# A change to a kernel

A Trainium2 kernel in raw Bass. Each change is traced through the code before it is run; then its result is given, and at the end why.

## The kernel

This version passes the check below. Parts that the changes do not touch are left out, as marked.

~~~python
import concourse.bass as bass
from concourse import mybir
from contextlib import ExitStack
F32 = mybir.dt.float32
BF16 = mybir.dt.bfloat16
F16 = mybir.dt.float16
I32 = mybir.dt.int32
ALU = mybir.AluOpType
ACT = mybir.ActivationFunctionType
AX = mybir.AxisListType
REDUCE_MAX = bass.bass_isa.ReduceOp.max
REDUCE_ADD = bass.bass_isa.ReduceOp.add
P = 128
# ... lines 14 to 16 left out
WINDOWS = 50
NODES_PAD = WINDOWS * P
NOWHERE = NODES_PAD
TILES = -(-EDGES // P)
# ... lines 21 to 32 left out
CARRY = -(-TILES // P)
ALL_WINDOWS = WINDOWS + CARRY
TABLE_ROWS = NODES_PAD + 2 * P
PAIR_BATCH = 8
PAIR_BATCHES = -(-TILES // PAIR_BATCH)
PAIR_TILES = PAIR_BATCH * PAIR_BATCHES
BLOCK = P * WINDOWS * P
# ... lines 40 to 50 left out
class Memory:
    def __init__(self, nc, ctx):
        def sb(name, shape, dtype=F32):
            return ctx.enter_context(nc.sbuf_tensor(name, shape, dtype))
        self.nc = nc
        self.ctx = ctx
        self.early = ExitStack()
        self.turn = ctx.enter_context(nc.semaphore("turn"))
        self.projection = sems(nc, ctx, *("project_" + s for s in (
            "transposed", "copied", "summed", "sums_free", "prepared")))
# ... lines 61 to 79 left out
        self.carry_same = sb("carry_same", [P, CARRY, P])
        self.carry_row = sb("carry_row", [P, CARRY], I32)
        self.carry_dst = sb("carry_dst", [P, CARRY], I32)
# ... lines 83 to 95 left out
        self.blocks = nc.dram_tensor("blocks", [(ALL_WINDOWS * BLOCK + PAIR_TILES * P) // P, P], BF16).ap()
        self.carried1 = nc.dram_tensor("carried1", [TABLE_ROWS, 2 * D + 2], F32).ap()
        self.carried2 = nc.dram_tensor("carried2", [TABLE_ROWS, D + 2], F32).ap()
        self.key_rows = nc.dram_tensor("key_rows", [CARRY * P, P], I32).ap()
        self.carry_rows = nc.dram_tensor("carry_rows", [1, CARRY * P], I32).ap()
        self.sums1 = nc.dram_tensor("sums1", [NODES_PAD, 2 * D + 2], F32).ap()
        self.sums2 = nc.dram_tensor("sums2", [NODES_PAD, D + 2], F32).ap()
        self.b_rows = nc.dram_tensor("b_rows", [NODES_PAD, 2 * D], F32).ap()
    def hold(self, ctx, name, nodes=False, acc=False):
        if nodes:
            self.nodes = ctx.enter_context(self.nc.sbuf_tensor(name + "_nodes", [P, WINDOWS, 2 * D], F32))
        if acc:
            self.acc = ctx.enter_context(self.nc.sbuf_tensor(name + "_acc", [P, WINDOWS, 2 * D + 2], F32))
def sems(nc, ctx, *names):
    return [ctx.enter_context(nc.semaphore(n)) for n in names]
def by_window(rows):
# ... lines 112 to 124 stand in the diff
    first, end = asked[0] * STEPS, (asked[-1] + 1) * STEPS
    regs = [eng.alloc_register(f"{name}{u}") for u in range(first, end)]
    start = group * ROW + first
    if not isinstance(group, int):
        start = mem.nc.s_assert_within(start, 0, GROUPS_MAX * ROW - len(regs), skip_runtime_bounds_check_because=(
            "a group is at most the one after the last, and there are GROUPS_MAX - 2 at most"))
    eng.load(regs, mem.steps[0:1, bass.ds(start, len(regs))])
    values = [eng.snap(r, donate=True, min_val=0, max_val=limits[u]) for u, r in zip(range(first, end), regs)]
    return [values[k * STEPS - first:(k + 1) * STEPS - first] for k in range(asked[0], asked[-1] + 1)]
def groups_if_wide(eng, mem):
    return eng.value_load(mem.passes[0:1, 0:1], min_val=0, max_val=GROUPS), 0
# ... lines 136 to 142 stand in the diff
        def sb(name, shape, dtype=F32):
            return ctx.enter_context(nc.sbuf_tensor(name, shape, dtype))
        dst_i = sb("dst_i", [P, TILES_PAD], I32)
        lane_i = sb("lane_i", [P, 1], I32)
        column_i = sb("column_i", [P, P], I32)
        base_i = sb("base_i", [P, WINDOWS], I32)
        tile_i = sb("tile_i", [P, TILE_ROWS], I32)
        step_i = sb("step_i", [P, STEP_COLUMNS], I32)
        tile_dst = sb("tile_dst", [P, TILE_ROWS, P], I32)
        tile_src = sb("tile_src", [P, TILE_ROWS, P], I32)
        tile_key = sb("tile_key", [P, TILE_ROWS, P], I32)
        v_in = sb("v_in", [P, WINDOWS])
        tile_no = sb("tile_no", [P, TILE_ROWS])
        lowest = sb("lowest", [P, TILE_ROWS])
# ... lines 157 to 178 left out
        with nc.Block() as block:
            @block.sync
            def _(sp):
# ... lines 182 to 186 left out
                sp.dma_start(mem.agg[:], a["L0_gnn_agg_weight"].broadcast_to([P, 1])).then_inc(nodes_in, 16)
                for dst, name in ((mem.w0, "L0_W"), (mem.w2, "L2_W"), (mem.w3, "L3_W")):
                    sp.dma_start(dst[:], a[name]).then_inc(nodes_in, 16)
                for j, name in enumerate(("homo", "hete", "self")):
                    sp.dma_start(mem.w1[:, j, :], a["L1_W_" + name]).then_inc(nodes_in, 16)
                    sp.dma_start(mem.b1[:, j, :], a["L1_b_" + name].broadcast_to([P, D])).then_inc(nodes_in, 16)
                for dst, name in ((mem.b0, "L0_b"), (mem.b2, "L2_b"), (mem.b3, "L3_b")):
                    sp.dma_start(dst[:], a[name].broadcast_to(list(dst.shape))).then_inc(nodes_in, 16)
# ... lines 195 to 201 left out
                sp.wait_ge(rows_stored, 16 * (3 + CARRY))
                for c in range(CARRY):
# ... lines 204 to 206 left out
                sp.wait_ge(stored, 16 * (2 + CARRY))
            @block.scalar
            def _(act):
                act.wait_ge(zeros_made, 1)
                for w in range(ZEROED_EARLY):
                    zero_window(act, mem, w).then_inc(mem.zeroed, 16)
                whole = PAIR_TILES // P
                rest = PAIR_TILES - whole * P
                act.dma_start(tile_src[:, 0:whole, :], a["src_rows"][0:whole * P, :].rearrange("(c p) e -> p c e", p=P)
                              ).then_inc(sources_in, 16)
                act.dma_start(tile_src[0:rest, whole, :], a["src_rows"][whole * P:PAIR_TILES, :]).then_inc(sources_in, 16)
                act.wait_ge(tiles_in, 32)
                act.dma_start(mem.carry_rows[:, 0:1], tile_dst[P - 1:P, CARRY - 1, P - 1:P]).then_inc(rows_stored, 16)
                for c in range(CARRY):
                    rows = min(P, CARRY * P - 1 - P * c)
                    act.dma_start(mem.carry_rows[:, P * c + 1:P * c + 1 + rows].rearrange("o p -> p o"), tile_dst[0:rows, c, P - 1:P]
                                  ).then_inc(rows_stored, 16)
                act.wait_ge(keys_made, 1)
# ... lines 225 to 231 stand in the diff
                pool.iota(base_i[:], [[P, WINDOWS]], base=0, channel_multiplier=0)
                pool.iota(tile_i[:], [[P, TILE_ROWS]], base=0, channel_multiplier=1)
                pool.iota(step_i[:], [[1, STEP_COLUMNS]], base=-STEPS,
                          channel_multiplier=GROUPS_PER_PARTITION * STEPS).then_inc(const_made, 1)
                pool.wait_ge(edges_ready, 1)
                pool.partition_all_reduce(over_all[:], first_last[:], P, REDUCE_MAX).then_inc(all_reduced, 1)
            @block.vector
            def _(dve):
                done = [0]
                def link_op(ins):
                    done[0] += 1
                    ins.then_inc(link, 1)
                    dve.wait_ge(link, done[0])
# ... lines 245 to 257 left out
                base = mem.window_base[:].unsqueeze(2).broadcast_to(shape)
                nc.vector.tensor_tensor(low_side[:], base, lowest[:].unsqueeze(1).broadcast_to(shape), ALU.subtract)
                link_op(nc.vector.tensor_tensor(high_side[:], highest[:].unsqueeze(1).broadcast_to(shape), base, ALU.subtract))
                link_op(nc.vector.tensor_scalar(high_side[:], high_side[:], 0.0, None, ALU.is_ge))
                link_op(nc.vector.scalar_tensor_tensor(low_side[:], low_side[:], float(1 - P), high_side[:],
                                                       ALU.is_ge, ALU.mult))
                tiles = tile_no[:].unsqueeze(1).broadcast_to(shape)
# ... lines 265 to 284 left out
                rest = slice(0, PAIR_TILES - whole * P)
# ... lines 286 to 292 left out
                link_op(nc.vector.tensor_scalar(ended_at[:], ended_at[:], float(PAIR_BATCH - 1), None, ALU.add))
# ... lines 294 to 304 left out
                link_op(nc.vector.tensor_scalar(jump[:, 0:WINDOWS - 1], jump[:, 0:WINDOWS - 1], float(TILE_CODE), 1.0,
                                                ALU.mult, ALU.add))
                link_op(nc.vector.tensor_scalar(code[:], step_f[:], count[:, 0:1], float(TILE_CODE),
                                                ALU.add, ALU.mult))
                for w in range(WINDOWS - 1):
                    link_op(nc.vector.tensor_scalar(part[:], step_f[:], ended[:, w:w + 1], jump[:, w:w + 1],
                                                    ALU.is_ge, ALU.mult))
# ... lines 312 to 314 left out
                link_op(nc.vector.tensor_scalar(part[:], step_f[:], total, float(TILE_CODE * EMPTY_TILE + WINDOWS - 1),
                                                ALU.is_ge, ALU.mult))
# ... lines 317 to 325 left out
                link_op(nc.vector.tensor_scalar(small[:, 0:1], mem.narrow[:], -float(GROUPS), float(GROUPS),
# ... lines 327 to 330 left out
                nc.vector.tensor_copy(mem.shift[:], small[:, 2:4].unsqueeze(1).broadcast_to([P, WINDOWS, 2]))
def phase_project(nc, mem, name, sources, products, width, finish, prepare=None):
    with ExitStack() as ctx:
        def ps(tag, shape):
            return [ctx.enter_context(nc.psum_tensor(f"{name}_{tag}{s}", shape, F32)) for s in range(2)]
        turned, sums = ps("turned", [P, len(sources), P]), ps("sums", [P, width])
        transposed, copied, summed, sums_free, prepared = mem.projection
        before = WINDOWS * mem.projections
        mem.projections += 1
        call = mem.projections
        with nc.Block() as block:
            @block.tensor
            def _(pe):
                def turn(w):
                    if w >= 2:
                        pe.wait_ge(copied, before + w - 1)
                    for j, source in enumerate(sources):
                        last = nc.tensor.transpose(turned[w % 2][:, j, :], source[:, w, :], mem.ident[:])
                    last.then_inc(transposed, 1)
                def multiply(w):
# ... lines 351 to 353 left out
                    for k, (j, weight) in enumerate(products):
                        last = nc.tensor.matmul(sums[w % 2][:], mem.xt[:, w % 2, j, :], weight,
                                                start=(k == 0), stop=(k == len(products) - 1))
                    last.then_inc(summed, 1)
# ... lines 358 to 364 left out
            def _(act):
                for w in range(WINDOWS):
                    act.wait_ge(transposed, before + w + 1)
                    if w >= 2:
                        act.wait_ge(summed, before + w - 1)
                    nc.scalar.activation(mem.xt[:, w % 2, 0:len(sources), :], turned[w % 2][:],
                                         ACT.Copy).then_inc(copied, 1)
            @block.vector
            def _(dve):
# ... lines 374 to 376 left out
                for w in range(WINDOWS):
                    dve.wait_ge(summed, before + w + 1)
                    finish(dve, w, sums[w % 2]).then_inc(sums_free, 1)
CHUNK = 10
def phase_norm(nc, mem, name, before, store, load=None):
    chunks = [slice(c, c + CHUNK) for c in range(0, WINDOWS, CHUNK)]
    with ExitStack() as ctx:
        total = ctx.enter_context(nc.sbuf_tensor(f"{name}_total", [P, WINDOWS], F32))
        mean = ctx.enter_context(nc.sbuf_tensor(f"{name}_mean", [P, WINDOWS], F32))
        square = ctx.enter_context(nc.sbuf_tensor(f"{name}_square", [P, WINDOWS], F32))
        var = ctx.enter_context(nc.sbuf_tensor(f"{name}_var", [P, WINDOWS], F32))
        sigma = ctx.enter_context(nc.sbuf_tensor(f"{name}_sigma", [P, WINDOWS], F32))
        scale = ctx.enter_context(nc.sbuf_tensor(f"{name}_scale", [P, WINDOWS], F32))
# ... lines 390 to 396 left out
        shape = [P, CHUNK, D]
        with nc.Block() as block:
            @block.vector
            def _(dve):
                for n, c in enumerate(chunks):
# ... lines 402 to 407 left out
                    nc.vector.tensor_tensor(mem.x[:, c, :], mem.x[:, c, :],
                                            mean[:, c].unsqueeze(2).broadcast_to(shape),
                                            ALU.subtract).then_inc(centred, 1)
                for n, c in enumerate(chunks):
# ... lines 412 to 420 left out
                for c in chunks:
                    nc.vector.tensor_tensor(mem.x[:, c, :], mem.x[:, c, :],
                                            scale[:, c].unsqueeze(2).broadcast_to(shape),
                                            ALU.mult).then_inc(normed, 1)
            @block.scalar
            def _(act):
                for n, c in enumerate(chunks):
# ... lines 428 to 432 left out
            def _(sp):
# ... lines 434 to 437 left out
                for n, c in enumerate(chunks):
# ... lines 439 to 468 left out
def phase_blocks(nc, mem, pieces):
    with ExitStack() as ctx:
        def sb(name, shape, dtype=F32):
            return ctx.enter_context(nc.sbuf_tensor("b0_" + name, shape, dtype))
        ident = sb("ident", [P, P], BF16)
        first_seen = sb("first_seen", [P, P])
        keys = sb("keys", [P, 2, PAIR_BATCH, P], I32)
        same = sb("same", [P, 2, PAIR_BATCH, P])
        count = sb("count", [P, PAIR_TILES])
        value = sb("value", [P, PAIR_TILES], BF16)
        place = sb("place", [P, PAIR_TILES], I32)
        spare = sb("spare", [P, PAIR_TILES], I32)
        before = sb("before", [P, PAIR_TILES], I32)
        row_f = count
        part_f = sb("part_f", [P, PAIR_TILES])
        part_i = sb("part_i", [P, PAIR_TILES], I32)
        later = sb("later", [P, 2, PAIR_BATCH], I32)
        message = sb("message", [P, 2, PART, D])
# ... lines 487 to 493 stand in the diff
            nc, ctx, *("b0_" + n for n in (
                "before_in", "made", "link", "counted", "built", "turned_made", "turned_copied",
                "summed", "added")))
# ... lines 497 to 503 stand in the diff
        stored = sems(nc, ctx, "m0_stored0", "m0_stored1")
        x_ps, message_ps = [sums_ps[k][:, 0, :] for k in range(2)], [sums_ps[k][:, 0, :] for k in range(2, 4)]
        with nc.Block() as block:
            @block.sync
            def _(sp):
                sp.dma_start(before[:], mem.carry_rows[:, 0:PAIR_TILES].broadcast_to([P, PAIR_TILES])
                             ).then_inc(before_in, 16)
                for n in range(WINDOWS // PART):
                    sp.wait_ge(message_made, PART * (n + 1))
                    sp.dma_start(by_window(mem.message_rows[n * PART * P:(n + 1) * PART * P, :]), message[:, n % 2]
                                 ).then_inc(stored[n % 2], 16)
                for b in range(PAIR_BATCHES):
                    if b >= 2:
                        sp.wait_ge(counted, b - 1)
                    sp.dma_start(keys[:, b % 2].rearrange("p t e -> p (t e)"),
                                 mem.key_rows[b * PAIR_BATCH:(b + 1) * PAIR_BATCH].rearrange("(o t) e -> o (t e)", o=1)
                                 .broadcast_to([P, P * PAIR_BATCH])
                                 ).then_inc(keys_in[b % 2], 16)
            @block.vector
            def _(dve):
                done = 0
                def linked(ins):
                    nonlocal done
                    ins.then_inc(link, 1)
                    done += 1
                    dve.wait_ge(link, done)
                nc.vector.tensor_copy(ident[:], mem.ident[:])
                linked(nc.vector.tensor_scalar(first_seen[:], mem.column[:], mem.lane[:], LATER, ALU.is_lt, ALU.mult))
                nc.vector.tensor_scalar(first_seen[:], first_seen[:], 1.0, None, ALU.add)
                cols = slice(0, PAIR_TILES)
                dst, src = mem.dst_f[:, cols], mem.src_i[:, cols]
                dve.wait_ge(made, 1)
                linked(nc.vector.tensor_copy(row_f[:], part_i[:]))
                dve.wait_ge(before_in, 16)
                linked(nc.vector.tensor_tensor(row_f[:], row_f[:], dst, ALU.subtract))
# ... lines 539 to 544 stand in the diff
                linked(nc.vector.scalar_tensor_tensor(row_f[:], place[:], float(P), part_i[:], ALU.mult, ALU.add))
                linked(nc.vector.tensor_scalar(part_i[:], src, 7, None, ALU.logical_shift_right))
                linked(nc.vector.scalar_tensor_tensor(place[:], row_f[:], float(WINDOWS), part_i[:], ALU.mult, ALU.add))
                linked(nc.vector.tensor_scalar(place[:], place[:], 7, None, ALU.logical_shift_left))
                linked(nc.vector.tensor_scalar(before[:], before[:], P - 1, None, ALU.bitwise_and))
                linked(nc.vector.tensor_tensor(place[:], place[:], before[:], ALU.bitwise_or))
                linked(nc.vector.tensor_tensor(spare[:], spare[:], place[:], ALU.bitwise_xor))
                linked(nc.vector.tensor_scalar(mem.b0[:], mem.b0[:], mem.agg[:], None, ALU.mult))
                def copy_turned(w):
                    dve.wait_ge(x_turned, w + 1)
                    if w >= 2:
                        dve.wait_ge(message_summed, w - 1)
                    nc.vector.tensor_copy(mem.xt[:, w % 2, 0, :], x_ps[w % 2]).then_inc(x_copied, 1)
                copy_turned(0)
                for n in range(WINDOWS // PART):
# ... lines 560 to 569 left out
                    c = slice(n * PART, n * PART + PART)
                    done = split_pieces(nc, dve, [pieces[:, c, k, :] for k in range(PIECES)], message[:, n % 2], rest[:, 0:PART, :],
                                        link, done)
                for b in range(PAIR_BATCHES):
                    dve.wait_ge(keys_in[b % 2], 16 * (b // 2 + 1))
                    c = slice(PAIR_BATCH * b, PAIR_BATCH * b + PAIR_BATCH)
                    shape = [P, PAIR_BATCH, P]
                    linked(nc.vector.tensor_tensor(keys[:, b % 2], keys[:, b % 2],
                                                   mem.key[:, c].unsqueeze(2).broadcast_to(shape), ALU.bitwise_xor))
                    linked(nc.vector.scalar_tensor_tensor(same[:, b % 2], keys[:, b % 2], 0.0,
                                                          first_seen[:].unsqueeze(1).broadcast_to(shape),
                                                          ALU.is_equal, ALU.mult))
                    linked(nc.vector.tensor_reduce(count[:, c], same[:, b % 2], AX.X, ALU.add))
                    nc.vector.tensor_copy(value[:, c], count[:, c])
                    linked(nc.vector.tensor_scalar(later[:, b % 2, :], count[:, c], LATER - 0.5, -1.0,
                                                   ALU.is_gt, ALU.mult))
                    linked(nc.vector.tensor_tensor(later[:, b % 2, :], later[:, b % 2, :], spare[:, c], ALU.bitwise_and))
                    nc.vector.tensor_tensor(place[:, c], place[:, c], later[:, b % 2, :],
                                            ALU.bitwise_xor).then_inc(counted, 1)
                dve.wait_ge(carried_in, 16 * CARRY)
                done = split_pieces(nc, dve, [pieces[:, WINDOWS:ALL_WINDOWS, k, :] for k in range(PIECES)],
                                    carried[:], rest[:, 0:CARRY, :], link, done)
                dve.sem_inc(message_made, 1)
                for j, w in enumerate(order):
                    for c in range(SUMS):
                        k = slice(SUM * c, min(SUM * c + SUM, WINDOWS))
                        n = SUMS * j + c
                        dve.wait_ge(summed, n + 1)
# ... lines 598 to 602 left out
            def _(pool):
                pool.iota(spare[:], [[P, PAIR_TILES]], base=ALL_WINDOWS * BLOCK, channel_multiplier=1)
# ... lines 605 to 607 left out
                for c in range(CARRY):
# ... lines 609 to 611 left out
                pool.wait_ge(mem.zeroed, 16 * ALL_WINDOWS)
                for b in range(PAIR_BATCHES):
                    pool.wait_ge(counted, b + 1)
                    for t in range(PAIR_BATCH * b, min(PAIR_BATCH * (b + 1), TILES)):
                        pool.indirect_dma_start(flat, bass.IndirectOffsetOnAxis(ap=place[:, t:t + 1], axis=0),
                                                value[:, t:t + 1], None).then_inc(placed[b % 4], 16)
                    if b >= 2:
                        pool.wait_ge(placed[(b - 2) % 4], 16 * PAIR_BATCH * ((b - 2) // 4 + 1))
                        pool.sem_inc(built, 1)
                for b in range(PAIR_BATCHES - 2, PAIR_BATCHES):
                    tiles = PAIR_BATCH * (b // 4 + 1) - (PAIR_TILES - TILES if b == PAIR_BATCHES - 1 else 0)
                    pool.wait_ge(placed[b % 4], 16 * tiles)
                    pool.sem_inc(built, 1)
            @block.scalar
            def _(act):
                for w in range(ZEROED_EARLY, ALL_WINDOWS):
                    zero_window(act, mem, w).then_inc(mem.zeroed, 16)
                def load(j):
                    w = order[j]
# ... lines 631 to 637 stand in the diff
                load(0)
                load(1)
                for j in range(ALL_WINDOWS):
                    if j >= 2:
                        act.wait_ge(summed, SUMS * (j - 1))
                    for c in range(TURNS):
                        n = TURNS * j + c
                        k = slice(TURN * c, min(TURN * c + TURN, WINDOWS))
                        act.wait_ge(turned_made, n + 1)
                        nc.scalar.activation(turned[:, j % 2, k, :], turned_ps[n % 2][:, 0:k.stop - k.start, :],
                                             ACT.Copy).then_inc(turned_copied, 1)
                    if j + 2 < ALL_WINDOWS:
                        load(j + 2)
            @block.tensor
            def _(pe):
                def turn(j):
                    pe.wait_ge(blocks_in[j % 2], 16 * (j // 2 + 1))
                    for c in range(TURNS):
# ... lines 656 to 658 left out
                        for i, k in enumerate(range(TURN * c, min(TURN * c + TURN, WINDOWS))):
                            last = nc.tensor.transpose(turned_ps[n % 2][:, i, :], blocks[:, j % 2, k, :], ident[:])
                        last.then_inc(turned_made, 1)
                def multiply(j):
                    w = order[j]
                    if w == WINDOWS:
                        pe.wait_ge(message_made, WINDOWS + 1)
                    for c in range(SUMS):
# ... lines 667 to 671 left out
                        for i, k in enumerate(blocks_of):
                            for e in range(PIECES):
                                last = nc.tensor.matmul(sums_ps[n % SUM_BANKS][:, i, :], turned[:, j % 2, k, :],
                                                        pieces[:, w, e, :], start=(e == 0), stop=(e == PIECES - 1))
                        last.then_inc(summed, 1)
# ... lines 677 to 694 left out
                for j in range(1, ALL_WINDOWS):
                    turn(j)
                    multiply(j - 1)
                multiply(ALL_WINDOWS - 1)
# ... lines 699 to 710 left out
BLOCK_SLOTS = 3
TOGETHER = 3
LAG = CARRY + BLOCK_SLOTS
LOW = 2048.0
def phase_dense(nc, mem, name, pieces, width, table, out_rows, prepare, beside=None):
    with ExitStack() as ctx:
        def sb(tag, shape, dtype=F32):
            return ctx.enter_context(nc.sbuf_tensor(f"{name}_{tag}", shape, dtype))
        count, columns = pieces.shape[2], pieces.shape[3]
        low = columns > width
        blocks = sb("blocks", [P, BLOCK_SLOTS, WINDOWS, P], BF16)
        carried = sb("carried", [P, CARRY, width])
        rows = sb("rows", [P, ROW_SLOTS, width])
        sums_ps = [ctx.enter_context(nc.psum_tensor(f"{name}_sums_ps{k}", [P, columns], F32)) for k in range(SUM_SLOTS)]
        joined_ps = [ctx.enter_context(nc.psum_tensor(f"{name}_joined_ps{k}", [P, width], F32)) for k in range(2)]
        (prepared, summed, high_copied, copied, joined_made, joined_copied, scattered, stored) = sems(
            nc, ctx, *(f"{name}_{s}" for s in (
                "prepared", "summed", "high_copied", "copied", "joined_made", "joined_copied", "scattered", "stored")))
        blocks_in = sems(nc, ctx, *(f"{name}_blocks_in{k}" for k in range(BLOCK_SLOTS)))
        rows_in = sems(nc, ctx, *(f"{name}_rows_in{k}" for k in range(ROW_SLOTS)))
        order = list(range(WINDOWS, ALL_WINDOWS)) + list(range(WINDOWS))
        with nc.Block() as block:
            @block.sync
            def _(sp):
                def load_rows(w):
                    if w == 0:
                        sp.wait_ge(scattered, 16 * CARRY)
                    if w >= ROW_SLOTS:
                        sp.wait_ge(stored, 16 * (w - ROW_SLOTS + 1))
                    sp.dma_start(rows[:, w % ROW_SLOTS, :], table[w * P:w * P + P, :]).then_inc(rows_in[w % ROW_SLOTS], 16)
                def store_rows(w):
                    sp.wait_ge(copied, CARRY + w + 1)
                    sp.dma_start(out_rows[w * P:w * P + P, :], rows[:, w % ROW_SLOTS, :]).then_inc(stored, 16)
# ... lines 744 to 750 stand in the diff
                        store_rows(j - LAG - 1)
                for w in range(ALL_WINDOWS - LAG, WINDOWS):
                    load_rows(w)
# ... lines 754 to 761 stand in the diff
                for c in range(CARRY):
                    dve.wait_ge(summed, c + 1)
                    sums = sums_ps[c % SUM_SLOTS]
                    last = nc.vector.tensor_copy(carried[:, c, :], sums[:, 0:width])
                    if low:
                        last.then_inc(high_copied, 1)
                        dve.wait_ge(high_copied, c + 1)
                        last = nc.vector.scalar_tensor_tensor(carried[:, c, 0:D], sums[:, width:columns], 1.0 / LOW,
                                                              carried[:, c, 0:D], ALU.mult, ALU.add)
                    last.then_inc(copied, 1)
                for c in range(CARRY):
                    dve.wait_ge(joined_made, c + 1)
                    nc.vector.tensor_copy(carried[:, c, :], joined_ps[c % 2][:]).then_inc(joined_copied, 1)
                for w in range(WINDOWS):
                    dve.wait_ge(summed, CARRY + w + 1)
                    dve.wait_ge(rows_in[w % ROW_SLOTS], 16 * (w // ROW_SLOTS + 1))
                    row, sums = rows[:, w % ROW_SLOTS, :], sums_ps[(CARRY + w) % SUM_SLOTS]
                    last = nc.vector.tensor_tensor(row, row, sums[:, 0:width], ALU.add)
                    if low:
                        last.then_inc(high_copied, 1)
                        dve.wait_ge(high_copied, CARRY + w + 1)
# ... lines 783 to 786 left out
            def _(pool):
                for c in range(CARRY):
                    pool.wait_ge(joined_copied, c + 1)
                    if c:
                        pool.wait_ge(scattered, 16 * c)
                    pool.indirect_dma_start(table, bass.IndirectOffsetOnAxis(ap=mem.carry_row[:, c:c + 1], axis=0),
                                            carried[:, c, :], None, compute_op=ALU.add).then_inc(scattered, 16)
            @block.tensor
            def _(pe):
                def multiply(j, k):
                    for e in range(count):
                        last = nc.tensor.matmul(sums_ps[j % SUM_SLOTS][:], blocks[:, j % BLOCK_SLOTS, k, :],
                                                pieces[:, k, e, :], start=(k == 0 and e == 0),
                                                stop=(k == WINDOWS - 1 and e == count - 1))
                    return last
                for k in range(WINDOWS):
                    if k % DENSE_CHUNK == 0:
# ... lines 804 to 815 stand in the diff
                        last = multiply(j, k)
                    last.then_inc(summed, 1)
                    if j == CARRY:
                        pe.wait_ge(copied, CARRY)
                        for c in range(CARRY):
                            if c >= 2:
                                pe.wait_ge(joined_copied, c - 1)
                            nc.tensor.matmul(joined_ps[c % 2][:], mem.carry_same[:, c, :], carried[:, c, :],
                                             start=True, stop=True).then_inc(joined_made, 1)
DENSE_CHUNK = 5
def phase_carry(nc, mem):
    with ExitStack() as ctx:
        def sb(name, shape, dtype=F32):
            return ctx.enter_context(nc.sbuf_tensor("c0_" + name, shape, dtype))
        across = sb("across", [P, CARRY, P], I32)
        dst = sb("dst", [P, CARRY])
        earlier = sb("earlier", [P, P])
        seen = sb("seen", [P, CARRY, P])
        count = sb("count", [P, CARRY])
        spare = sb("spare", [P, CARRY])
        link, across_in = sems(nc, ctx, "c0_link", "c0_across_in")
        with nc.Block() as block:
            @block.sync
            def _(sp):
                sp.dma_start(across[:].rearrange("p c e -> p (c e)"), mem.carry_rows.broadcast_to([P, CARRY * P])
# ... lines 841 to 844 left out
            def _(dve):
                done = 0
                def linked(ins):
                    nonlocal done
                    ins.then_inc(link, 1)
                    done += 1
                    dve.wait_ge(link, done)
                nc.vector.memset(mem.step_src[:, GROUPS * STEPS:], 0)
                nc.vector.tensor_scalar(earlier[:], mem.column[:], mem.lane[:], None, ALU.is_lt)
                linked(nc.vector.tensor_copy(dst[:], mem.carry_dst[:]))
                dve.wait_ge(across_in, 32)
                for c in range(CARRY):
                    last = nc.vector.tensor_scalar(mem.carry_same[:, c, :], across[:, c, :], dst[:, c:c + 1], None,
                                                   ALU.is_equal)
                linked(last)
                for c in range(CARRY):
                    last = nc.vector.scalar_tensor_tensor(seen[:, c, :], mem.carry_same[:, c, :], 1.0, earlier[:],
                                                          ALU.mult, ALU.mult, accum_out=count[:, c:c + 1])
                linked(last)
                linked(nc.vector.tensor_scalar(count[:], count[:], 0.0, None, ALU.is_gt))
                linked(nc.vector.tensor_scalar(spare[:], dst[:], -1.0, mem.lane[:], ALU.mult, ALU.add))
                linked(nc.vector.tensor_scalar(spare[:], spare[:], float(NODES_PAD + 1), None, ALU.add))
                linked(nc.vector.tensor_tensor(spare[:], spare[:], count[:], ALU.mult))
                linked(nc.vector.tensor_tensor(spare[:], spare[:], dst[:], ALU.add))
                linked(nc.vector.tensor_copy(mem.carry_row[:], spare[:]))
def phase_maxima(nc, mem, v_rows, count):
    with ExitStack() as ctx:
        def sb(name, shape, dtype=F32):
            return ctx.enter_context(nc.sbuf_tensor("max_" + name, shape, dtype))
        index = sb("index", [P, STEPS], I32)
# ... lines 875 to 877 left out
        only = sb("only", [P, STEPS, 2, P])
        best = sb("best", [P, STEPS, 2])
        top = sb("top", [P, WINDOWS, 2])
        only_ps = [ctx.enter_context(nc.psum_tensor(f"max_only_ps{k}", [P, 2, P], F32)) for k in range(STEPS)]
        index_in, chain, only_made, turned, kept = sems(
            nc, ctx, *("max_" + n for n in ("index_in", "chain", "only_made", "turned", "kept")))
        v_in = sems(nc, ctx, "max_v_in")[0]
        with nc.Block() as block:
            @block.gpsimd
            def _(pool):
                n, first = count(pool, mem)
                with pool.If(n > 0):
                    with pool.Fori(0, n) as g:
                        pool.wait_ge(index_in, g + 1)
                        pool.sem_inc(mem.turn, 1)
                        for u in range(STEPS):
                            pool.indirect_dma_start(v[:, u:u + 1], None, v_rows,
                                                    bass.IndirectOffsetOnAxis(ap=index[:, u:u + 1], axis=0)
                                                    ).then_inc(v_in, 16)
            @block.scalar
            def _(act):
                n, first = count(act, mem)
                with act.If(n > 0):
                    act.sem_inc(kept, 1)
                    with act.Fori(0, n) as g:
                        (t,) = step_registers(act, mem, "max_act", g + first, tiles=True)
                        act.wait_ge(kept, STEPS * g + 1)
                        for u in range(STEPS):
                            last = nc.scalar.activation(index[:, u:u + 1], mem.src_i[:, bass.ds(t[u], 1)], ACT.Copy)
                        last.then_inc(index_in, 1)
            @block.vector
            def _(dve):
                n, first = count(dve, mem)
                with dve.If(n > 0):
                    nc.vector.memset(top[:], LOWEST).then_inc(chain, 1)
                    with dve.Fori(0, n) as g:
# ... lines 914 to 928 left out
                        dve.wait_ge(turned, g + 1)
# ... lines 930 to 944 left out
            def _(pe):
                n, first = count(pe, mem)
                with pe.If(n > 0):
                    with pe.Fori(0, n) as g:
# ... lines 949 to 952 left out
                        last.then_inc(turned, 1)
def phase_attend(nc, mem, v_rows, count):
    with ExitStack() as ctx:
        def sb(name, shape, dtype=F32):
            return ctx.enter_context(nc.sbuf_tensor("s1_" + name, shape, dtype))
        def ps(name, shape):
            return ctx.enter_context(nc.psum_tensor("s1_" + name, shape, F32))
        index = sb("index", [P, STEPS], I32)
# ... lines 961 to 973 left out
        (index_in, onehots, turned, turned_copied, shifts, chain, exp_in, weights_made, messages, summed,
         added) = sems(nc, ctx, *("s1_" + n for n in (
             "index_in", "onehots", "turned", "turned_copied", "shifts", "chain", "exp_in", "weights_made",
             "messages", "summed", "added")))
        rows_in = sems(nc, ctx, "s1_rows_in")[0]
        with nc.Block() as block:
            @block.gpsimd
            def _(pool):
                n, first = count(pool, mem)
                with pool.If(n > 0):
                    with pool.Fori(0, n) as g:
                        pool.wait_ge(index_in, g + 1)
                        pool.sem_inc(mem.turn, 1)
                        for u in range(STEPS):
                            place = bass.IndirectOffsetOnAxis(ap=index[:, u:u + 1], axis=0)
# ... lines 989 to 991 left out
            def _(act):
                n, first = count(act, mem)
                with act.If(n > 0):
                    act.sem_inc(summed, 1)
                    with act.Fori(0, n) as g:
                        (t,) = step_registers(act, mem, "s1_act", g + first, tiles=True)
                        act.wait_ge(summed, g + 1)
                        for u in range(STEPS):
                            last = nc.scalar.activation(index[:, u:u + 1], mem.src_i[:, bass.ds(t[u], 1)], ACT.Copy)
                        last.then_inc(index_in, 1)
                        act.wait_ge(turned, g + 1)
# ... lines 1003 to 1008 left out
            def _(dve):
                n, first = count(dve, mem)
                nc.vector.memset(mem.acc[:], 0.0).then_inc(added, 1)
                with dve.If(n > 0):
                    with dve.Fori(0, n) as g:
                        w, t = step_registers(dve, mem, "s1_dve", g + first, windows=True, tiles=True)
                        dve.wait_ge(summed, g + 1)
# ... lines 1016 to 1027 left out
                        for h in range(2):
                            b = slice(HALF * h, HALF * h + HALF)
# ... lines 1030 to 1043 left out
                        dve.wait_ge(summed, g + 2)
# ... lines 1045 to 1051 left out
            def _(pe):
                n, first = count(pe, mem)
                with pe.If(n > 0):
                    with pe.Fori(0, n) as g:
# ... lines 1056 to 1059 left out
                        last.then_inc(turned, 1)
# ... lines 1061 to 1072 left out
                        last.then_inc(summed, 1)
def phase_gate(nc, mem, edge_attr):
    with ExitStack() as ctx:
        def sb(name, shape, dtype=F32):
            return ctx.enter_context(nc.sbuf_tensor("s3_" + name, shape, dtype))
        def pair(name, shape):
            return [ctx.enter_context(nc.psum_tensor(f"s3_{name}{k}", shape, F32)) for k in range(2)]
# ... lines 1080 to 1087 left out
        (cleared, rows_ready, onehots, turned, turned_copied, products, z_made, abs_made, exp_made, log_made,
         soft_made, gate_made, messages, summed, added) = sems(
            nc, ctx, *("s3_" + n for n in (
                "cleared", "rows_ready", "onehots", "turned", "turned_copied", "products", "z_made", "abs_made",
                "exp_made", "log_made", "soft_made", "gate_made", "messages", "summed", "added")))
# ... lines 1093 to 1095 left out
        def span(q):
            q %= BATCHES
            return slice(BATCH * q, BATCH * q + BATCH)
        def halves(ap):
            return ap.rearrange("p s (k d) -> p s k d", k=2)
        with nc.Block() as block:
# ... lines 1102 to 1124 left out
            def _(act):
# ... lines 1126 to 1131 left out
                with act.Fori(0, n + 1) as g:
                    for q in range(BATCHES):
                        j = BATCHES * g + q
                        last, gate = soft[:, span(q - 1), :, :], soft[:, span(q - 2), 0, :]
                        act.wait_ge(turned, j + 1)
# ... lines 1137 to 1149 left out
            def _(dve):
# ... lines 1151 to 1157 left out
                with dve.Fori(0, n + 1) as g:
# ... lines 1159 to 1162 left out
                    for q in range(BATCHES):
                        j = BATCHES * g + q
                        dve.wait_ge(summed, j + 1)
# ... lines 1166 to 1182 left out
            def _(pe):
                pe.sem_inc(products, PRODUCT_CREDIT)
                pe.sem_inc(summed, 1)
                n = GROUPS
                with pe.Fori(0, n + 1) as g:
                    (w,) = step_registers(pe, mem, "s3_pe", g, windows=True)
                    for q in range(BATCHES):
# ... lines 1190 to 1192 left out
                        for i, u in enumerate(steps_of(q)):
                            nc.tensor.matmul(z_ps[q % 2][:, i, 0:2 * D], edge[:, u, :], mem.w3[:, 2, :], start=True, stop=False)
                        pe.wait_ge(onehots, j + 1)
                        for i, u in enumerate(steps_of(q)):
                            last = nc.tensor.transpose(into_t_ps[q % 2][:, i, :], into[:, u, :], mem.ident[:])
                        last.then_inc(turned, 1)
# ... lines 1199 to 1204 left out
                        last.then_inc(summed, 1)
                        pe.wait_ge(turned_copied, j + 1)
                        for i, u in enumerate(steps_of(q)):
# ... lines 1208 to 1210 left out
def layer0(nc, mem, a):
    with mem.early as ctx:
        pieces = ctx.enter_context(nc.sbuf_tensor("m0_pieces", [P, ALL_WINDOWS, PIECES, D], BF16))
# ... lines 1214 to 1217 left out
def load_sums(nc, mem, name, rows, width):
    with nc.semaphore(name + "_sums_in") as sums_in:
# ... lines 1220 to 1224 left out
def layer1(nc, mem, a):
    mem.steps = mem.ctx.enter_context(nc.sbuf_tensor("steps", [1, GROUPS_MAX * ROW], I32))
# ... lines 1227 to 1238 left out
    with ExitStack() as ctx:
        def sb(name, shape, dtype=F32):
            return ctx.enter_context(nc.sbuf_tensor("weigh_" + name, shape, dtype))
# ... lines 1242 to 1267 left out
        def weigh(dve, prepared):
            done = 4
            shape = [P, DENSE_CHUNK, D]
            for c in range(0, WINDOWS, DENSE_CHUNK):
                k = slice(c, c + DENSE_CHUNK)
                for i in range(2):
                    nc.vector.tensor_tensor(weighted[:, :, i * D:i * D + D], mem.x[:, k, :],
                                            taken[:, k, i].unsqueeze(2).broadcast_to(shape), ALU.mult)
# ... lines 1276 to 1288 left out
    with ExitStack() as ctx:
        mem.hold(ctx, "l1", acc=True)
        load_sums(nc, mem, "l1", mem.sums1, 2 * D + 2)
        inverse = ctx.enter_context(nc.sbuf_tensor("l1_inverse", [P, WINDOWS, 2], F32))
        (link,) = sems(nc, ctx, "l1_link")
        shape = [P, WINDOWS, D]
        def normalise(dve):
# ... lines 1296 to 1302 left out
            for j in range(2):
                part = mem.acc[:, :, j * D:j * D + D]
                nc.vector.tensor_tensor(part, part, inverse[:, :, j].unsqueeze(2).broadcast_to(shape),
# ... lines 1306 to 1310 left out
        def add_bias(dve, n, c):
            nc.vector.tensor_tensor(mem.x[:, c, :], mem.x[:, c, :],
                                    mem.b1[:, 0, :].unsqueeze(1).broadcast_to([P, CHUNK, D]),
# ... lines 1314 to 1318 left out
def layer2(nc, mem):
    with ExitStack() as ctx:
        pieces = ctx.enter_context(nc.sbuf_tensor("l2_pieces", [P, WINDOWS, 1, 2 * D + 2], F16))
        rest = ctx.enter_context(nc.sbuf_tensor("l2_rest", [P, 2, DENSE_CHUNK, D], F32))
        (split,) = sems(nc, ctx, "l2_split")
        def split_rows(dve, prepared):
            for n, c in enumerate(range(0, WINDOWS, DENSE_CHUNK)):
                k = slice(c, c + DENSE_CHUNK)
# ... lines 1327 to 1332 left out
    with ExitStack() as ctx:
        mem.hold(ctx, "l2", nodes=True, acc=True)
        load_sums(nc, mem, "l2", mem.sums2, D + 2)
        def sb(name, shape):
            return ctx.enter_context(nc.sbuf_tensor("l2_" + name, shape, F32))
# ... lines 1338 to 1345 left out
        shape = [P, WINDOWS, D]
        degree = mem.acc[:, :, D]
        def divide(dve):
# ... lines 1349 to 1352 left out
            nc.vector.tensor_tensor(mem.acc[:, :, 0:D], mem.acc[:, :, 0:D],
                                    inverse[:].unsqueeze(2).broadcast_to(shape), ALU.mult).then_inc(link, 1)
# ... lines 1355 to 1360 left out
        with nc.Block() as block:
# ... lines 1362 to 1369 left out
            def _(dve):
                nc.vector.tensor_scalar(real[:], mem.window_base[:], mem.lane[:], float(NODES), ALU.add, ALU.is_lt)
# ... lines 1372 to 1417 left out
        mem = Memory(nc, ctx)
# ... lines 1419 to 1423 left out
def kernel(**inputs):
# ... lines 1425 to 1430 left out
    def nodes(name):
        a = np.asarray(inputs[name])
        return np.concatenate([a, np.zeros((NODES_PAD - NODES,) + a.shape[1:], a.dtype)])
# ... lines 1434 to 1438 left out
    arrays = {
# ... lines 1440 to 1442 left out
        "dst_cols": edges("dst", NOWHERE, TILES_PAD).T,
        "dst_tiles": edges("dst", NOWHERE, TILE_ROWS * P).reshape(TILE_ROWS, P, P).transpose(1, 0, 2),
        "edge_attr": np.concatenate([edge_attr, np.zeros((TILES_PAD * P - EDGES, D), edge_attr.dtype)]).T,
# ... lines 1446 to 1469 left out
~~~

## The check

Each version is built for the chip and then run in the instruction-level simulator with its race detector on. The run must end, and the outputs must be finite and agree with the reference within bounds. A version can fail by a data race, a semaphore race, a deadlock, NaN or inf, wrong values, a read of memory that it has not written, or a refusal by the build. The simulator fills memory that was never written with NaN and refuses most reads of bytes that still belong to an earlier tile. The race detector takes semaphore waits and drains, with what follows from them, as order. Queue order serves between TensorE's matmuls and transposes, except in the row-tile case below; on another engine it does not order a compute instruction's write after an earlier compute instruction's read, whatever the distance. It also counts as data races, when nothing orders them, two engines on one PSUM bank and 32-partition quadrant, reads included; two matmuls from different row tiles of one tiling mode into one bank and quadrant; and two Pool instructions in which different Q7 cores both read or both write the same 16 partitions, the cores being counted from each operand's start partition. A wait on an engine's compute instruction covers its earlier compute instructions. Most reads of SBUF or PSUM bytes last written under another tensor's name are refused, padding included.

## Change 1, to the kernel above

~~~diff
--- before.py
+++ after.py
@@ -112,13 +112,11 @@
     return rows.rearrange("(w p) d -> p w d", p=P)
 def block_window(mem, w):
     return mem.blocks[w * BLOCK // P:(w + 1) * BLOCK // P, :].rearrange("(p k) r -> p k r", p=P)
-ZERO_BLOCKS = 10
 ZEROED_EARLY = 8
+CARRY_AFTER = 8
 PART = 5
 def zero_window(eng, mem, w):
-    shape = [P, WINDOWS // ZERO_BLOCKS, ZERO_BLOCKS, P]
-    return eng.dma_start(block_window(mem, w).rearrange("p (a k) r -> p a k r", k=ZERO_BLOCKS),
-                         mem.zeros[:].unsqueeze(1).broadcast_to(shape))
+    return eng.dma_start(block_window(mem, w), mem.turned[:, 0])
 def step_registers(eng, mem, name, group, windows=False, tiles=False, before=False):
     limits = [WINDOWS - 1] * STEPS + [TILES_PAD - 1] * STEPS + [WINDOWS - 1] * STEPS
     asked = [k for k, on in enumerate((windows, tiles, before)) if on]
@@ -136,7 +134,8 @@
 def window(ap, w):
     return ap[:, bass.ds(w, 1), :].rearrange("p a b -> p (a b)")
 def phase_setup(nc, mem, a):
-    mem.zeros = zeros = mem.early.enter_context(nc.sbuf_tensor("zeros", [P, ZERO_BLOCKS, P], BF16))
+    mem.turned = mem.early.enter_context(nc.sbuf_tensor("turned", [P, 2, WINDOWS, P], BF16))
+    zeros = mem.turned[:, 0]
     mem.key = mem.early.enter_context(nc.sbuf_tensor("key", [P, PAIR_TILES], I32))
     (mem.zeroed,) = sems(nc, mem.early, "zeroed")
     with ExitStack() as ctx:
@@ -225,7 +224,7 @@
                 act.dma_start(mem.key_rows.rearrange("(c p) e -> p c e", p=P), tile_key[:]).then_inc(rows_stored, 16)
             @block.gpsimd
             def _(pool):
-                pool.memset(zeros[:], 0.0)
+                pool.memset(zeros, 0.0)
                 pool.memset(zeros_wide[:], 0.0).then_inc(zeros_made, 1)
                 pool.iota(lane_i[:], [[0, 1]], base=0, channel_multiplier=1)
                 pool.iota(column_i[:], [[1, P]], base=0, channel_multiplier=0)
@@ -487,7 +486,7 @@
         rest = sb("rest", [P, CARRY, D])
         carried = sb("carried", [P, CARRY, D])
         blocks = sb("blocks", [P, 2, WINDOWS, P], BF16)
-        turned = sb("turned", [P, 2, WINDOWS, P], BF16)
+        turned = mem.turned
         turned_ps = [ctx.enter_context(nc.psum_tensor(f"b0_turned_ps{k}", [P, TURN, P], BF16)) for k in range(2)]
         sums_ps = [ctx.enter_context(nc.psum_tensor(f"b0_sums_ps{k}", [P, SUM, P], F32)) for k in range(SUM_BANKS)]
         (before_in, made, link, counted, built, turned_made, turned_copied, summed, added) = sems(
@@ -497,7 +496,12 @@
         keys_in = sems(nc, ctx, *(f"b0_keys_in{k}" for k in range(2)))
         placed = sems(nc, ctx, *(f"b0_placed{k}" for k in range(4)))
         blocks_in = sems(nc, ctx, *(f"b0_blocks_in{k}" for k in range(2)))
-        order = list(range(ALL_WINDOWS))
+        order = []
+        for w in range(WINDOWS):
+            order.append(w)
+            if w % CARRY_AFTER == CARRY_AFTER - 1 and w // CARRY_AFTER < CARRY - 1:
+                order.append(WINDOWS + w // CARRY_AFTER)
+        order.append(ALL_WINDOWS - 1)
         flat = mem.blocks.rearrange("n (r o) -> (n r) o", o=1)
         x_turned, x_copied, message_summed, message_made, carried_in = sems(nc, ctx, *("m0_" + n for n in (
             "x_turned", "x_copied", "message_summed", "message_made", "carried_in")))
@@ -539,6 +543,8 @@
                 linked(nc.vector.tensor_tensor(part_f[:], dst, before[:], ALU.is_equal))
                 linked(nc.vector.tensor_tensor(row_f[:], row_f[:], part_f[:], ALU.mult))
                 linked(nc.vector.tensor_tensor(row_f[:], row_f[:], dst, ALU.add))
+                linked(nc.vector.tensor_scalar(part_f[:], dst, float(NOWHERE), float(CARRY * P - 1), ALU.is_ge, ALU.mult))
+                linked(nc.vector.tensor_tensor(row_f[:], row_f[:], part_f[:], ALU.add))
                 linked(nc.vector.tensor_copy(before[:], row_f[:]))
                 linked(nc.vector.tensor_scalar(place[:], before[:], 7, None, ALU.logical_shift_right))
                 linked(nc.vector.tensor_scalar(part_i[:], src, P - 1, None, ALU.bitwise_and))
@@ -631,7 +637,7 @@
                     if w < WINDOWS:
                         act.wait_ge(built, act.value_load(mem.last_batch[0:1, w:w + 1], min_val=1, max_val=PAIR_BATCHES))
                     else:
-                        act.wait_ge(built, PAIR_BATCHES)
+                        act.wait_ge(built, min(P // PAIR_BATCH * (w - WINDOWS + 1), PAIR_BATCHES))
                     if j >= 2:
                         act.wait_ge(turned_made, TURNS * (j - 1))
                     act.dma_start(blocks[:, j % 2], block_window(mem, w)).then_inc(blocks_in[j % 2], 16)
@@ -744,7 +750,12 @@
                 for j, w in enumerate(order):
                     if j >= BLOCK_SLOTS:
                         sp.wait_ge(summed, j - BLOCK_SLOTS + 1)
-                    sp.dma_start(blocks[:, j % BLOCK_SLOTS], block_window(mem, w)).then_inc(blocks_in[j % BLOCK_SLOTS], 16)
+                    near, far = slice(0, WINDOWS // 2), slice(WINDOWS // 2, WINDOWS)
+                    sp.dma_start(blocks[:, j % BLOCK_SLOTS, near], block_window(mem, w)[:, near]
+                                 ).then_inc(blocks_in[j % BLOCK_SLOTS], 16)
+                    if beside:
+                        sp.dma_start(blocks[:, j % BLOCK_SLOTS, far], block_window(mem, w)[:, far]
+                                     ).then_inc(blocks_in[j % BLOCK_SLOTS], 16)
                     if j >= LAG:
                         load_rows(j - LAG)
                     if j >= LAG + 1:
@@ -754,8 +765,14 @@
                     store_rows(w - 1)
                 store_rows(WINDOWS - 1)
                 sp.wait_ge(stored, 16 * WINDOWS)
-            if beside:
-                block.scalar(beside)
+            def load_far(act):
+                far = slice(WINDOWS // 2, WINDOWS)
+                for j, w in enumerate(order):
+                    if j >= BLOCK_SLOTS:
+                        act.wait_ge(summed, j - BLOCK_SLOTS + 1)
+                    act.dma_start(blocks[:, j % BLOCK_SLOTS, far], block_window(mem, w)[:, far]
+                                  ).then_inc(blocks_in[j % BLOCK_SLOTS], 16)
+            block.scalar(beside or load_far)
             @block.vector
             def _(dve):
                 prepare(dve, prepared)
@@ -804,12 +821,12 @@
                         pe.wait_ge(prepared, k // DENSE_CHUNK + 1)
                     for j in range(TOGETHER):
                         if k == 0:
-                            pe.wait_ge(blocks_in[j], 16)
+                            pe.wait_ge(blocks_in[j], 32)
                         last = multiply(j, k)
                         if k == WINDOWS - 1:
                             last.then_inc(summed, 1)
                 for j in range(TOGETHER, ALL_WINDOWS):
-                    pe.wait_ge(blocks_in[j % BLOCK_SLOTS], 16 * (j // BLOCK_SLOTS + 1))
+                    pe.wait_ge(blocks_in[j % BLOCK_SLOTS], 32 * (j // BLOCK_SLOTS + 1))
                     if j >= SUM_SLOTS:
                         pe.wait_ge(copied, j + 1 - SUM_SLOTS)
                     for k in range(WINDOWS):
~~~

### Trace

1. The diff in order.
- `zero_window` takes zeros from `mem.turned[:, 0]` instead of `mem.zeros`; `CARRY_AFTER = 8` is new.
- `phase_setup` allocates `turned` [P, 2, WINDOWS, P] BF16 in `mem.early`, and the Pool memset covers its half 0.
- `phase_blocks` drops its own `turned` and uses `mem.turned`.
- `order` interleaves carry windows with the ordinary ones.
- Two DVE ops on `part_f` and `row_f` move padding edges.
- The `built` wait for a carry window becomes `min(16 * (w - 49), PAIR_BATCHES)`.
- `phase_dense` splits each block load into `near` and `far`; ScalarE issues `far` where there is no `beside`. PE's `blocks_in` waits go from 16 to 32 per use.

2. Zero source, first write. `pool.memset(zeros, 0.0)` precedes `pool.memset(zeros_wide[:], 0.0).then_inc(zeros_made, 1)`, and ScalarE does `act.wait_ge(zeros_made, 1)` before `zero_window`. A wait on the second memset covers the first. Source and destination are both [P, 50, P] BF16. The bytes are read under the name that wrote them, `turned`, which lives in `mem.early` through `phase_blocks`. This closes.

3. Can ScalarE overwrite half 0 while a zeroing DMA still reads it? The first writer is `nc.scalar.activation(turned[:, j % 2, k, :], ...)` at j = 0. Before it, `load(0)` waits for `built` at 1 or more (`min_val=1`). Pool adds to `built` only after `pool.wait_ge(mem.zeroed, 16 * ALL_WINDOWS)`, which needs every zeroing DMA, the eight early ones included. The Trainium skill's DMA page says the full increment means that the data has landed, so the reads are over too. The chain DMA, `zeroed`, Pool, `built`, ScalarE orders the write. Half 1 has no earlier reader.

4. Space. `turned` is 2·50·128·2 = 25,600 bytes per partition; `zeros` was 10·128·2 = 2,560. `phase_blocks` therefore shrinks by 2,560, and setup grows by 23,040. Setup's total cannot be formed from the printed lines. Its printed tile arrays are CARRY-scale, while `phase_blocks` also holds `blocks` at 25,600, `keys` and `same` at 8,192 each, `message`, `pieces` and several [P, PAIR_TILES] buffers. Setup is probably not the tighter phase, though this stays unproved.

5. Is every window in `order` once? Carry c is appended after w = 8c + 7 when c < CARRY − 1, so c reaches at most 5 (w = 47); the last carry is appended at the end. This is complete if CARRY is at most 7. `rest` is [P, CARRY, D] and is sliced `0:PART`, so CARRY is at least 5. The value of EDGES is left out. For CARRY = 7 the order is 0..7, 50, 8..15, 51, ..., 40..47, 55, 48, 49, 56: 57 entries, none repeated.

6. Do indices follow j rather than w? `blocks`, `turned`, `turned_ps` and `sums_ps` all rotate by j or n, `load` takes `order[j]`, and `pieces[:, w, ...]` takes w. `if w == WINDOWS: pe.wait_ge(message_made, WINDOWS + 1)` now falls at j = 8. Carries 51 and up come later in PE order, so their pieces are covered.

7. Does that earlier wait deadlock? DVE gives the last `message_made` after the `PAIR_BATCHES` loop and `carried_in`. Besides DVE's own `link`, that loop waits only for `keys_in`, which SP feeds against `counted`. Pool scatters on `counted` and `mem.zeroed`. None of these printed waits needs PE's window loop. PE may stop earlier on full sum banks; DVE then reaches its `summed` loop and drains them. ScalarE at j = 9 needs `summed` of 8·SUMS, supplied by windows 0 to 7, which precede the carry. No cycle appears.

8. Early load of a carry window: are all of its writes placed? An edge of tile t carried from the previous tile gets the row in `part_i`, whose iota is left out; the old layout and `place` point to NODES_PAD + t. Window 50 + c then holds tiles 128c to 128c + 127, batches 16c to 16c + 15. The wait values are 16, 32, ..., and the last is capped at `PAIR_BATCHES`. Pool increments `built` in batch order, each after its `placed` count. The values match.

9. Padding edges would break this: their dst is NOWHERE = 6400, row 0 of window 50, written by the last tile. The new ops add CARRY·P − 1 where dst ≥ 6400, giving row 6400 + CARRY·128 − 1 in the last window, whose load waits for all batches. The new ops are both `linked`, so `part_f` and `row_f` are ordered.

10. Suspicion: can a padding edge that equals `before` get NODES_PAD + t plus the addend, past `ALL_WINDOWS`? That needs the previous tile to end in padding. Pool scatters only t < TILES, and TILES = ceil(EDGES / P), so tile TILES − 2 is full of real edges. For tile 0, `before` is the wrapped last entry, and its dsts are real. Columns past TILES may hold such places, but nothing uses them as offsets.

11. What does the new row mean? Its carry destination is the last dst of tile CARRY·P − 2. The setup line `tile_src[0:rest, whole, :]` requires a nonempty `rest`, so PAIR_TILES is not a multiple of 128 and TILES is at most CARRY·P − 8. That destination is NOWHERE, as row 0's wrapped entry was, and no real tile uses the row. In the dense phases it joins NOWHERE rows, and `carry_row` sends it to row 6400 or a spare row. No node's sum changes.

12. Dense loads. With `beside`, SP issues both halves; otherwise SP issues `near` and ScalarE `far`. Either way each slot use adds 32. PE waits 32 for j = 0, 1, 2; j = 3 waits 64 on slot 0; j = 56 waits 32·19 = 608 on slot 2.

13. Can a later use's increment meet an earlier wait, or overwrite a slot still being read? The loads for j wait for `summed` ≥ j − 2, which PE signals after finishing j − 3 in that slot. PE had already passed that slot's wait, so increments of two uses never mix. `near` is 0:25 and `far` 25:50, disjoint and together whole. ScalarE has the same `summed` gate, and the `TOGETHER` loop increments `summed` in j order. This closes race and deadlock alike.

14. Forecast: no printed line leads to a failure. The riskiest new access is the activation overwriting the zero source; `pool.wait_ge(mem.zeroed, 16 * ALL_WINDOWS)` before `built` closes it. What remains is the unseen setup total and the unseen CARRY bound, so a pass is expected.

Verdict before the run: it passes the check (chance of passing: 82 in 100).

### Result

The version passed the check.

## Why change 1 passed

A near version failed with a data race:

~~~text
RaceCondition: Single-core race (core 0)
WRITE(blocks) without proper synchronization with prior op READ(blocks) that updates b0_blocks_in0 to 80, but this WRITE only waited on b0_blocks_in0 >= 0. Both are SDMA packets (numbered per (queue, engine) ring, over the whole run, in the order their producers registered them): prior is packets on HWDGE queue of Activation (qActDynamicHW) engines 0,1,2,3,4,5,6,7,8,9,10,11,12,13,14,15 (#76 on engine 0); current is packet #837 on SWDGE queue 0 (qPoolDynamic) engine 2: different DMA queues, and nothing but a waited semaphore orders packets across queues. Remedy: wait the earlier DMA's semaphore [cut]
[cut]
~~~

From that version to this one:

~~~diff
--- before.py
+++ after.py
@@ -503,5 +503,4 @@
                 order.append(WINDOWS + w // CARRY_AFTER)
         order.append(ALL_WINDOWS - 1)
-        first_carry = order.index(WINDOWS)
         flat = mem.blocks.rearrange("n (r o) -> (n r) o", o=1)
         x_turned, x_copied, message_summed, message_made, carried_in = sems(nc, ctx, *("m0_" + n for n in (
@@ -545,4 +544,6 @@
                 linked(nc.vector.tensor_tensor(row_f[:], row_f[:], part_f[:], ALU.mult))
                 linked(nc.vector.tensor_tensor(row_f[:], row_f[:], dst, ALU.add))
+                linked(nc.vector.tensor_scalar(part_f[:], dst, float(NOWHERE), float(CARRY * P - 1), ALU.is_ge, ALU.mult))
+                linked(nc.vector.tensor_tensor(row_f[:], row_f[:], part_f[:], ALU.add))
                 linked(nc.vector.tensor_copy(before[:], row_f[:]))
                 linked(nc.vector.tensor_scalar(place[:], before[:], 7, None, ALU.logical_shift_right))
~~~

The easiest break is the early load of a carry window. It is now loaded once `built` reaches `min(P // PAIR_BATCH * (w - WINDOWS + 1), PAIR_BATCHES)`, so no later scatter may land in it. A carried edge of tile t goes to row NODES_PAD + t (the iota behind it is left out), which by the `place` arithmetic lies in window WINDOWS + t // 128, and the wait covers every batch up to the last that writes there.

A padding edge breaks the rule: its dst is `NOWHERE` = NODES_PAD = 6400, and 6400 // 128 = 50, so it is row 0 of window 50, the first carry window. Of the tiles that are scattered, only the last, TILES - 1, holds it. The added pair of lines, `float(NOWHERE), float(CARRY * P - 1), ALU.is_ge, ALU.mult` and the add into `row_f`, moves it to the last row of the last carry window, whose load waits for every batch.

The near version lacks that pair. Its message fits: the prior op is a read of `blocks` by a DMA on the Activation queue that takes `b0_blocks_in0` to 80, the fifth load of slot 0, hence j = 8, which `order` makes window 50. The later write is a packet on the Pool queue, the scatter, and nothing orders it after that read. The message does not name the scattered element, but the pair changes only rows whose dst is at least `NOWHERE`, which is padding, and with it the race is gone.

On a chip. No chip run of this version is shown, and a pass in the simulator leaves that open.

The trace in hindsight. The forecast was right, and steps 8 to 10 decided it: step 9 names the padding row in window 50 and the two ops that move it, which is the near version's race.

Step 4 is right that the tile arrays are CARRY-scale: TILE_ROWS is not printed, but the DMA of `tile_key[:]` into `mem.key_rows`, which has CARRY * P rows, makes it equal to CARRY. It does not mention `dst_i`, which setup declares as [P, TILES_PAD]. Its doubt about setup's space is settled by the pass.

Steps 5 and 11 rest on left-out values (EDGES, CARRY), step 8 on the unseen iota of `part_i`, and step 11 on what the wrapped entry holds. The run settles that the order and the outputs hold for this size. Recounted: 57 entries for CARRY = 7, and 608 = 32·19 at j = 56, both right.

To carry over. When a load of a DRAM region is moved ahead of the last scatter, check every class of element scattered there, padding included, for one whose address falls in the region but whose batch comes after the new wait.
